# A change to a kernel

A Trainium2 kernel in Tile for eight cores. Each change is traced through the code before it is run; then its result is given, and at the end why.

## The inputs

From the reference program:

~~~python
kernel_name = 'mk_metaformer_d1_conv_nhwc512_r4_25d84a'
~~~

The reference program's inputs, by name, type and shape, before any split over the cores:

~~~text
x: bfloat16 [16, 16, 48, 128]
L0_conv_Wq: bfloat16 [128, 128]
L0_conv_Wk: bfloat16 [128, 128]
L0_conv_Wv: bfloat16 [128, 128]
L0_conv_Wo: bfloat16 [128, 128]
L0_conv_rel_pos_bias: bfloat16 [95, 8]
L0_conv_particle_rel_pos_bias: bfloat16 [31, 8]
L0_ffn_Wg: bfloat16 [128, 8]
L0_ffn_W1: bfloat16 [8, 128, 512]
L0_ffn_b1: bfloat16 [8, 512]
L0_ffn_W2: bfloat16 [8, 512, 128]
L0_ffn_b2: bfloat16 [8, 128]
~~~

## The kernel

This version passes the check below.

~~~python
import math
import concourse.bass as bass
import concourse.tile as tile
from concourse import mybir
from concourse.masks import make_identity
BF = mybir.dt.bfloat16
F32 = mybir.dt.float32
ALU = mybir.AluOpType
ACTF = mybir.ActivationFunctionType
NB = 2
T, N, C = 48, 16, 128
L = T * N
TL, TG = 6, 8
NI = 12
MASK = -1.0e30
def input_shard_spec():
    return {"x": (("core_a", "core_b", "hbm"), None, None, None)}
def kernel(tc: tile.TileContext, ins: dict, outs: list) -> None:
    nc = tc.nc
    x, out = ins["x"], outs[0]
    Wq, Wk, Wv, Wo = (ins["L0_conv_" + n] for n in ("Wq", "Wk", "Wv", "Wo"))
    rel, prel = ins["L0_conv_rel_pos_bias"], ins["L0_conv_particle_rel_pos_bias"]
    Wg, W1, b1, W2, b2 = (ins["L0_ffn_" + n] for n in ("Wg", "W1", "b1", "W2", "b2"))
    from contextlib import ExitStack
    with ExitStack() as ctx:
        const = ctx.enter_context(tc.sbuf_pool(name="const", bufs=1))
        work = ctx.enter_context(tc.sbuf_pool(name="work", bufs=2))
        ppool = ctx.enter_context(tc.sbuf_pool(name="ppool", bufs=6))
        hpool = ctx.enter_context(tc.sbuf_pool(name="hpool", bufs=4))
        ps_big = ctx.enter_context(tc.psum_pool(name="ps_big", bufs=2))
        ps_m = ctx.enter_context(tc.psum_pool(name="ps_m", bufs=1))
        m_count = [0]
        m_tags = [["m0", "m1"]]
        def m_tile(shape, dtype, name):
            m_count[0] += 1
            return ps_m.tile(shape, dtype, name=name, tag=m_tags[0][m_count[0] % len(m_tags[0])])
        halves = [True]
        def mm(out, lhsT, rhs, start=True, stop=True):
            for c0 in ((0, 64) if halves[0] else (0,)):
                c = slice(c0, c0 + 64) if halves[0] else slice(0, 128)
                nc.tensor.matmul(out[c], lhsT=lhsT[:, c], rhs=rhs, start=start, stop=stop, skip_group_check=True)
        def tp(out, in_, ident=None):
            ident = identity if ident is None else ident
            for c0 in ((0, 64) if halves[0] else (0,)):
                c = slice(c0, c0 + 64) if halves[0] else slice(0, 128)
                nc.tensor.transpose(out[c], in_[:, c], ident[:])
        ET = mybir.EngineType
        ctx.enter_context(tc.manual_schedule(engines={ET.PE, ET.Activation, ET.DVE, ET.Pool}))
        X = const.tile([128, NB, L], BF, name="X")
        def load_x(eng, b, c0=0, c1=TL * C):
            eng.dma_start(out=X[:, b, c0:c1], in_=x[b].rearrange("n (tg tl) c -> (n tg) (tl c)", tl=TL)[:, c0:c1])
        wq = const.tile([128, 128], BF, name="wq")
        wk = const.tile([128, 128], BF, name="wk")
        wv = const.tile([128, 128], BF, name="wv")
        Tt = const.tile([128, T, 8], BF, name="Tt")
        Pt = const.tile([128, N, 8], BF, name="Pt")
        ra, pa = rel[:, :], prel[:, :]
        def load_tables(eng, h0):
            eng.dma_start(out=Tt[h0 + 16:h0 + 64].rearrange("p t h -> p (t h)"),
                          in_=bass.AP(ra.tensor, ra.offset, [[8, 48], [1, 384]]))
            eng.dma_start(out=Pt[h0:h0 + 16].rearrange("p t h -> p (t h)"),
                          in_=bass.AP(pa.tensor, pa.offset, [[8, 16], [1, 128]]))
        load_x(nc.sync, 0, 0, 384)
        load_x(nc.sync, 0, 384, 768)
        eps1 = const.tile([128, 1], F32, name="eps1")
        Et = const.tile([128, T], BF, name="Et")
        En = const.tile([128, N], BF, name="En")
        maskc = const.tile([128, 4], F32, name="maskc")
        nc.vector.memset(eps1[:], 1e-6)
        for t_ in (Et, En, maskc):
            nc.vector.memset(t_[:], 1.0)
        warm = const.tile([128, 512], BF, name="warm")
        nc.vector.memset(warm[:], 0.0)
        nc.vector.memset(Tt[:], 0.0)
        nc.vector.memset(Pt[:], 0.0)
        load_tables(nc.sync, 64)
        nc.sync.dma_start(out=wk[:], in_=Wk[:, :])
        nc.sync.dma_start(out=wq[:], in_=Wq[:, :])
        nc.sync.dma_start(out=wv[:], in_=Wv[:, :])
        load_tables(nc.sync, 0)
        load_x(nc.sync, 1)
        woa = const.tile([128, 2, 128], BF, name="woa")
        wg = const.tile([128, 8], BF, name="wg")
        b2r = const.tile([128, 128], BF, name="b2r")
        w1 = const.tile([128, 8, 512], BF, name="w1")
        w1raw = const.tile([128, 8, 512], BF, name="w1raw")
        w1last = const.tile([128, 8, 512], BF, name="w1last")
        w2 = const.tile([128, 32, 128], BF, name="w2")
        w1f = w1[:].rearrange("p e f -> p (e f)")
        def late_loads():
            for a in range(4):
                nc.sync.dma_start(out=woa[32 * a:32 * a + 16, :, :],
                                  in_=Wo[:, :].rearrange("(g a e) c -> a e g c", g=2, a=4)[a])
            nc.sync.dma_start(out=wg[:], in_=Wg[:, :])
            nc.sync.dma_start(out=b2r[0:8], in_=b2[:, :])
            wl = W1[:, 127, :]
            nc.sync.dma_start(out=w1last[:], in_=bass.AP(wl.tensor, wl.offset, [[0, 128], [128 * 512, 8], [1, 512]]))
            for e in range(0, 8, 4):
                nc.sync.dma_start(out=w1raw[:, e:e + 4, :], in_=W1[e:e + 4].rearrange("e d f -> d e f"))
            for e in range(0, 8, 4):
                nc.sync.dma_start(out=w2[:, 4 * e:4 * e + 16, :],
                                  in_=W2[e:e + 4].rearrange("e (i p) d -> p (e i) d", p=128))
        mhalf = const.tile([128, 6], F32, name="mhalf")
        ebase = const.tile([128, 6], F32, name="ebase")
        sel4 = const.tile([128, 4], BF, name="sel4")
        onec = const.tile([128, 1], BF, name="onec")
        for t_ in (sel4, onec):
            nc.vector.memset(t_[:], 1.0)
        nc.vector.memset(b2r[:], 0.0)
        nc.vector.memset(mhalf[:], -0.5)
        nc.vector.memset(ebase[:], math.e)
        ident = identity = const.tile([128, 128], BF, name="ident")
        perm = const.tile([128, 128], BF, name="perm")
        def half_consts(h0):
            hs = slice(h0, h0 + 64)
            nc.gpsimd.affine_select(out=Et[hs], in_=Et[hs], pattern=[[1, T]],
                                    compare_op=ALU.is_equal, fill=0.0, base=-63, channel_multiplier=1)
            nc.gpsimd.affine_select(out=En[hs], in_=En[hs], pattern=[[1, N]],
                                    compare_op=ALU.is_equal, fill=0.0, base=-15, channel_multiplier=1)
        def head_mask(h0):
            m = maskc[h0:h0 + 64]
            nc.gpsimd.affine_select(out=m, in_=m, pattern=[[-16, 4]],
                                    compare_op=ALU.is_ge, fill=0.0, base=0, channel_multiplier=1)
            nc.gpsimd.affine_select(out=m, in_=m, pattern=[[16, 4]],
                                    compare_op=ALU.is_ge, fill=0.0, base=15, channel_multiplier=-1)
        def causal(h0):
            hs = slice(h0, h0 + 64)
            nc.gpsimd.affine_select(out=Tt[hs], in_=Tt[hs], pattern=[[-1, T], [0, 8]],
                                    compare_op=ALU.is_ge, fill=MASK, base=63, channel_multiplier=-1)
        QAt = [const.tile([128, 2, L], BF, name=f"qa{b}") for b in range(NB)]
        QA = [[QAt[b][:, g] for g in range(2)] for b in range(NB)]
        KBt = [const.tile([128, 2, 4, NI, 64], BF, name=f"kb{b}") for b in range(NB)]
        KB = [[KBt[b][:, g] for g in range(2)] for b in range(NB)]
        VB = [const.tile([128, NI, 4, 64], BF, name=f"vb{b}") for b in range(NB)]
        qrows = [slice(0, 64), slice(64, 128)]
        brows = [slice(64, 128), slice(0, 64)]
        def onehot_rows(copy, g, parts=(0, 1)):
            r = brows[g]
            o = QA[0][g][r].rearrange("p (t n) -> p t n", n=N)
            if 0 in parts:
                copy(out=o, in_=Et[r].unsqueeze(2).broadcast_to([64, T, N]))
            if 1 in parts:
                copy(out=o[0:16], in_=En[r][0:16].unsqueeze(1).broadcast_to([16, T, N]))
        def bias_rows(eng, g, i0, ni):
            r = brows[g]
            eng.tensor_tensor(
                out=KB[0][g][r, :, i0:i0 + ni, :].rearrange("p a i (tl n) -> p a (i tl) n", n=N),
                in0=Tt[r, 4 * i0:4 * (i0 + ni), 4 * g:4 * g + 4].rearrange("p t a -> p a t").unsqueeze(3).broadcast_to([64, 4, 4 * ni, N]),
                in1=Pt[r, :, 4 * g:4 * g + 4].rearrange("p n a -> p a n").unsqueeze(2).broadcast_to([64, 4, 4 * ni, N]),
                op=ALU.add)
        def vb_static(b, eng):
            for e_, i0 in zip(eng, (0, 6)):
                e_.memset(VB[b][:, i0:i0 + 6], 0.0)
        def vb_ones(b, eng):
            for a2 in range(2):
                eng.memset(VB[b][64 * a2:64 * a2 + 64, :, :, 32 * a2 + 16:32 * a2 + 17], 1.0)
        def ln_stats(src, tg, nt=TL):
            st = work.tile([128, nt, 6], F32, name="st", tag="st" + tg)
            mv = work.tile([128, nt, 2], F32, name="mv", tag="mv" + tg)
            for tl in range(nt):
                nc.vector.bn_stats(out=st[:, tl, :], in_=src[:, tl, :])
            for tl in range(nt):
                nc.vector.bn_aggr(out=mv[:, tl, :], in_=st[:, tl, :])
            return mv
        def ln_rstd(mv, eps, tg, nt=TL):
            rs = work.tile([128, nt], F32, name="rs", tag="rs" + tg)
            ve = work.tile([128, nt], F32, name="ve", tag="ve" + tg)
            nc.vector.tensor_scalar(out=ve[:], in0=mv[:, :, 1], scalar1=eps, scalar2=None, op0=ALU.add)
            nc.gpsimd.tensor_tensor(out=rs[:], in0=ve[:], in1=mhalf[:, 0:nt], op=ALU.pow)
            return rs
        def ln_apply(src, dst, mv, rs, tls=range(TL)):
            for tl in tls:
                nc.vector.tensor_scalar(out=dst[:, tl, :], in0=src[:, tl, :], scalar1=mv[:, tl, 0:1],
                                        scalar2=rs[:, tl:tl + 1], op0=ALU.subtract, op1=ALU.mult)
        def x_tok(b):
            return X[:, b, :].rearrange("p (tl c) -> p tl c", c=C)
        XT = [const.tile([128, L], BF, name=f"XT{b}") for b in range(NB)]
        kT = [const.tile([128, L], BF, name=f"kT{b}") for b in range(NB)]
        def make_xt(b, xn, after=None):
            pt = m_tile([128, TL, 128], BF, "pt")
            for tl in range(TL):
                tp(pt[:, tl, :], xn[:, tl, :], perm)
            if after is not None:
                after()
            xt_out(b, pt)
        def xt_out(b, pt):
            for h in range(2):
                nc.vector.tensor_copy(
                    XT[b][:].rearrange("c (tg tl n) -> c tl tg n", tl=TL, n=N)[:, :, 4 * h:4 * h + 4],
                    pt[:].rearrange("c tl (tg n) -> c tl tg n", n=N)[:, :, 4 * h:4 * h + 4])
        def proj(b, w, h, out=None):
            p = m_tile([128, 384], F32, "pj") if out is None else out
            mm(p, w, XT[b][:, 384 * h:384 * h + 384])
            return p
        def k_out(b, p, h, c0=0, c1=384):
            nc.vector.tensor_copy(kT[b][:, 384 * h + c0:384 * h + c1], p[:, c0:c1])
        def q_out(b, p, c0, n, g, eng):
            r = qrows[g]
            o, i = QA[b][g][r, c0:c0 + n], p[r, 0:n]
            if eng is nc.scalar:
                nc.scalar.mul(out=o, in_=i, mul=0.25)
            else:
                nc.vector.tensor_scalar(out=o, in0=i, scalar1=0.25, scalar2=None, op0=ALU.mult)
        def k_blocks(b, g, i0, ni, src=None, eng=nc.vector):
            r = qrows[g]
            for ua in range(4):
                src = kT[b] if src is None else src
                eng.tensor_scalar(out=KB[b][g][r, ua, i0:i0 + ni, :],
                                  in0=src[r, 64 * i0:64 * (i0 + ni)].rearrange("p (i k) -> p i k", k=64),
                                  scalar1=maskc[r, ua:ua + 1], scalar2=None, op0=ALU.mult)
        def v_proj(b, i0):
            pv = m_tile([128, 6, 4, 16], F32, "pv")
            for i in range(6):
                for a2 in range(2):
                    nc.tensor.matmul(pv[64 * a2:64 * a2 + 64, i], lhsT=XT[b][:, 64 * (i0 + i):64 * (i0 + i) + 64],
                                     rhs=wv[:].rearrange("c (p a e) -> c a p e", a=2, e=16)[:, a2],
                                     start=(i == 0), stop=(i == 5), skip_group_check=True)
            for a2 in range(2):
                r = slice(64 * a2, 64 * a2 + 64)
                nc.vector.tensor_copy(VB[b][r, i0:i0 + 6, :, 32 * a2:32 * a2 + 16], pv[r])
        last_exp = [None]
        NOSYNC = mybir.DependencyInfo(mybir.DependencyClass.NoSync, mybir.DependencyReason.DATA)
        pieces = []
        pos = 0
        for i in range(NI):
            for u in range(2):
                q = 64 * i
                while q < L:
                    n = min(512 - pos % 512, (512 if q < 512 else L) - q)
                    pieces.append((pos, n, i, u, q))
                    pos += n
                    q += n
        total = pos
        first_k, last_k = {}, {}
        ptiles = []
        for t0 in range(0, total, 1024):
            mine = [pc for pc in pieces if t0 <= pc[0] < t0 + 1024]
            lists = [[pc for pc in mine if pc[3] == u] for u in range(2)]
            av = []
            while any(lists):
                av += [l.pop(0) for l in lists if l]
            ptiles.append((t0, min(1024, total - t0), mine, av))
        for tile_ in ptiles:
            for pc in tile_[3]:
                key = (pc[3], pc[4] >= 512)
                first_k.setdefault(key, pc)
                last_k[key] = pc
        lo_end = max(j for j, t_ in enumerate(ptiles) for pc in t_[3] if pc[4] < 512)
        def s_step(b, g, tile_):
            t0, w, mine, _ = tile_
            S = ps_big.tile([128, 1024], F32, name="S", tag="big")
            P = ppool.tile([128, 1024], BF, name="P")
            for (p, n, i, u, q) in mine:
                for a2 in range(2):
                    rows = slice(64 * a2, 64 * a2 + 64)
                    nc.tensor.matmul(S[rows, p - t0:p - t0 + n], lhsT=KB[b][g][:, 2 * u + a2, i, :],
                                     rhs=QA[b][g][:, q:q + n], start=True, stop=True)
            last_exp[0] = nc.scalar.activation(out=P[:, :w], in_=S[:, :w], func=ACTF.Exp)
            return P
        def av_step(b, g, tile_, P, accs):
            t0, w, _, av = tile_
            for pc in av:
                p, n, i, u, q = pc
                hi = q >= 512
                q0 = q - 512 * hi
                nc.tensor.matmul(accs[hi][64 * u:64 * u + 64, q0:q0 + n], lhsT=VB[b][:, i, 2 * g + u, :],
                                     rhs=P[:, p - t0:p - t0 + n], start=first_k[(u, hi)] is pc,
                                     stop=last_k[(u, hi)] is pc, skip_group_check=True)
        YSt = [const.tile([128, 2, L], BF, name=f"ys{b}") for b in range(NB)]
        YS = [[YSt[b][:, g] for g in range(2)] for b in range(NB)]
        def attention_stream(order, stages, ps_acc):
            slots = [(b, g, j) for (b, g) in order for j in range(len(ptiles))]
            accs = {}
            pend = []
            def flush():
                b, g, j, P = pend.pop(0)
                if j == 0:
                    accs[(b, g)] = [ps_acc.tile([128, 512], F32, name="accL", tag="accL")[:],
                                    ps_acc.tile([128, 256], F32, name="accH", tag="accH")[:]]
                a = accs[(b, g)]
                av_step(b, g, ptiles[j], P, a)
                if j == lo_end:
                    nc.vector.tensor_copy(YS[b][g][:, 0:512], a[0])
                if j == len(ptiles) - 1:
                    nc.vector.tensor_copy(YS[b][g][:, 512:768], a[1])
            for k, (b, g, j) in enumerate(slots):
                P = s_step(b, g, ptiles[j])
                pend.append((b, g, j, P))
                while len(pend) > (2 if k > 5 else 3) and not (pend[0][2] == 0 and len(pend) == 3 and k > 5):
                    flush()
                for f in stages.get(k, ()):
                    f()
            while pend:
                flush()
        flag = const.tile([1, NB], mybir.dt.int32, name="flag")
        okc = const.tile([128, NB], F32, name="okc")
        okb = const.tile([128, NB], BF, name="okb")
        SAFE = float(48 * 128)
        def check(b, lt):
            lf = lt[:].rearrange("p g j a -> p (g j a)")
            ge = work.tile([128, 48], F32, name="ge")
            nc.vector.tensor_scalar(out=ge[:], in0=lf, scalar1=1e-25, scalar2=None, op0=ALU.is_ge)
            ok = work.tile([128, 48], F32, name="ok")
            nc.vector.scalar_tensor_tensor(out=ok[:], in0=lf, scalar=1e30, in1=ge[:],
                                           op0=ALU.is_le, op1=ALU.mult, accum_out=okc[:, b:b + 1])
            nc.vector.tensor_copy(okb[:, b:b + 1], okc[:, b:b + 1])
        def count_bad(b):
            pc = m_tile([64, 1], F32, "pc")
            nc.tensor.matmul(pc[:], lhsT=okb[:, b:b + 1].broadcast_to([128, 64]), rhs=onec[:], start=True, stop=True)
            nc.vector.tensor_scalar(out=flag[:, b:b + 1], in0=pc[0:1], scalar1=-1.0, scalar2=SAFE, op0=ALU.mult, op1=ALU.add)
        selh = const.tile([4, 4, 64], BF, name="selh")
        def make_selh():
            nc.gpsimd.memset(selh[:], 1.0)
            nc.gpsimd.affine_select(out=selh[:], in_=selh[:], pattern=[[-1, 4], [0, 64]], compare_op=ALU.is_equal,
                                    fill=0.0, base=0, channel_multiplier=1)
        def attention_with_max(b, s_tile, acc_tile):
            kg = w1raw[:, 0:6, :].rearrange("p e f -> p (e f)").rearrange("p (a i k) -> p a i k", a=4, i=NI)
            vg = w1last[:, 0:3, :].rearrange("p e f -> p (e f)").rearrange("p (i g k) -> p i g k", i=NI, g=1)
            qg = w1last[:, 3:5, :].rearrange("p e f -> p (e f)")[:, 0:L].unsqueeze(1)
            with tc.For_i(0, 2, 1) as g:
                nc.vector.tensor_copy(qg, QAt[b][:, bass.ds(g, 1), :])
                nc.vector.tensor_copy(kg.rearrange("p a i k -> p (a i k)").unsqueeze(1),
                                      KBt[b][:].rearrange("p g a i k -> p g (a i k)")[:, bass.ds(g, 1), :])
                nc.vector.tensor_copy(vg, VB[b][:].rearrange("p i (g u) k -> p i g (u k)", u=2)[:, :, bass.ds(g, 1), :])
                mx = const.tile([128, 6, 4], F32, name="mx", tag="mx")
                nc.vector.memset(mx[:], -3.0e38)
                with tc.For_i(0, NI, 1) as i:
                    for j in range(6):
                        sp = s_tile([128, 4, 64], F32, "sp")
                        nc.tensor.matmul(sp[:], lhsT=qg[:, 0, 128 * j:128 * j + 128],
                                         rhs=kg[:, :, bass.ds(i, 1), :].rearrange("p a i k -> p a (i k)"),
                                         start=True, stop=True)
                        m1 = work.tile([128, 4], F32, name="m1")
                        nc.vector.tensor_reduce(out=m1[:], in_=sp[:], axis=mybir.AxisListType.X, op=ALU.max)
                        nc.vector.tensor_tensor(out=mx[:, j, :], in0=mx[:, j, :], in1=m1[:], op=ALU.max)
                nm = work.tile([128, 6, 4], BF, name="nm")
                nc.vector.tensor_scalar(out=nm[:], in0=mx[:], scalar1=-1.0, scalar2=None, op0=ALU.mult)
                pn = s_tile([4, L], BF, "pn")
                for j in range(6):
                    nc.tensor.transpose(pn[:, 128 * j:128 * j + 128], nm[:, j, :], ident[:])
                nmt = const.tile([4, L], BF, name="nmt", tag="nmt")
                nc.vector.tensor_copy(nmt[:], pn[:])
                ya = const.tile([128, L], F32, name="ya", tag="ya")
                nc.vector.memset(ya[:], 0.0)
                with tc.For_i(0, NI, 1) as i:
                    kbi = work.tile([128, 4, 64], BF, name="kbi")
                    nc.vector.tensor_copy(kbi[:], kg[:, :, bass.ds(i, 1), :].rearrange("p a i k -> p a (i k)"))
                    vbi = work.tile([128, 128], BF, name="vbi")
                    nc.vector.tensor_copy(vbi[:], vg[:, bass.ds(i, 1), 0, :].rearrange("p i k -> p (i k)"))
                    for q0 in (0, 384):
                        acc = acc_tile([128, 512], F32, "gacc")
                        for u in range(2):
                            S = s_tile([128, 512], F32, "fS")
                            P = work.tile([128, 384], BF, name="fP")
                            SS = work.tile([128, 384], F32, name="fSS")
                            nc.tensor.matmul(S[:, 0:384], lhsT=kbi[:, 2 * u:2 * u + 2, :].rearrange("p a k -> p (a k)"),
                                             rhs=qg[:, 0, q0:q0 + 384], start=True, stop=False)
                            nc.tensor.matmul(S[:, 0:384], lhsT=selh[:, 2 * u:2 * u + 2, :].rearrange("p a k -> p (a k)"),
                                             rhs=nmt[:, q0:q0 + 384], start=False, stop=True)
                            nc.vector.tensor_copy(SS[:], S[:, 0:384])
                            nc.scalar.activation(out=P[:], in_=SS[:], func=ACTF.Exp)
                            nc.tensor.matmul(acc[64 * u:64 * u + 64, 0:384], lhsT=vbi[:, 64 * u:64 * u + 64],
                                             rhs=P[:], start=True, stop=True, skip_group_check=True)
                        nc.vector.tensor_tensor(out=ya[:, q0:q0 + 384], in0=ya[:, q0:q0 + 384], in1=acc[:, 0:384], op=ALU.add)
                nc.vector.tensor_copy(YSt[b][:, bass.ds(g, 1), :].rearrange("p g l -> p (g l)"), ya[:])
        X1B = const.tile([128, NB, TL, C], F32, name="X1B")
        b2b = const.tile([128, 128], F32, name="b2b")
        two = const.tile([128, 128], BF, name="two")
        def b2_sum():
            pb2 = m_tile([128, 128], F32, "pb2")
            mm(pb2, two, b2r[:])
            nc.vector.tensor_copy(b2b[:], pb2[:])
        def fold_w1(e):
            nc.gpsimd.tensor_tensor(out=w1[:, e, :], in0=w1raw[:, e, :], in1=w1last[:, e, :], op=ALU.subtract)
            if e == 7:
                nc.sync.dma_start(out=w1[127:128], in_=b1[:, :].unsqueeze(0))
        tiles = [(b, tl) for b in range(NB) for tl in range(TL)]
        sizes = [4, 4, 2, 1, 1]
        chunks = [tiles[sum(sizes[:k]):sum(sizes[:k + 1])] for k in range(len(sizes))]
        XA = [const.tile([128, C], F32, name=f"xa{h}") for h in range(2)]
        WT = [const.tile([128, 2, n, 128], BF, name=f"wt{c}") for c, n in enumerate(sizes)]
        RXs = [const.tile([128, 2, 6, 4, 32], BF, name=f"rx{b}") for b in range(NB)]
        Rs = {}
        def normalizers(b, s_tile=m_tile):
            lt = s_tile([128, 2, 6, 4], F32, "lt")
            for g in range(2):
                for j in range(6):
                    mm(lt[:, g, j, :], YS[b][g][:, 128 * j:128 * j + 128], sel4[:])
            check(b, lt)
            R = work.tile([128, 2, 6, 4], BF, name="R")
            with nc.allow_low_precision("softmax normalizer in bf16"):
                nc.vector.reciprocal(out=R[:], in_=lt[:])
            Rs[b] = R
        def spread(b):
            for g in range(2):
                nc.vector.tensor_copy(RXs[b][:, g], Rs[b][:, g].unsqueeze(3).broadcast_to([128, 6, 4, 32]))
        def fallback(b, s_tile, acc_tile):
            bad = nc.values_load(flag[0:1, b:b + 1], min_val=0, max_val=int(SAFE))
            with tc.If(bad > 0, preferred_fallthrough_block=False):
                was, halves[0] = halves[0], False
                attention_with_max(b, s_tile, acc_tile)
                normalizers(b, s_tile)
                spread(b)
                halves[0] = was
                if b == 1:
                    nc.scalar.activation(out=junk[:, 1:2], in_=eps1[:], func=ACTF.Gelu)
        onesr = const.tile([1, 1024], BF, name="onesr")
        def ones_rows():
            for c, n in enumerate(sizes):
                nc.sync.dma_start(out=WT[c][127:128].rearrange("p k j t -> p (k j t)"), in_=onesr[:, 0:256 * n])
        YN = [[const.tile([128, L], BF, name=f"yn{b}{g}") for g in range(2)] for b in range(NB)]
        def post_norm(b, waits):
            waits = iter(waits)
            for g in range(2):
                for j0 in (0, 3):
                    rb = m_tile([128, 384], F32, "rb")
                    for j in range(3):
                        mm(rb[:, 128 * j:128 * j + 128], RXs[b][:, g, j0 + j].rearrange("p a e -> p (a e)"), ident[:])
                    cs = slice(128 * j0, 128 * j0 + 384)
                    hv = lambda ap: ap.rearrange("p (tg tl n) -> p tg tl n", tl=TL, n=N)
                    nc.vector.tensor_tensor(
                        out=YN[b][g][:].rearrange("p (tl n tg) -> p tg tl n", tl=TL, n=N)[:, 4 * (j0 // 3):4 * (j0 // 3) + 4],
                        in0=hv(YS[b][g][:, cs]), in1=hv(rb[:]), op=ALU.mult)
                    yield next(waits)
        def post_tiles(b, tl0, nt, on_act):
            X1 = work.tile([128, nt, C], F32, name="X1")
            for t0 in range(0, nt, 2):
                po = m_tile([128, 2, C], F32, "po")
                for j in range(2):
                    for g in range(2):
                        mm(po[:, j, :], YN[b][g][:, 128 * (tl0 + t0 + j):128 * (tl0 + t0 + j) + 128], woa[:, g, :],
                           start=g == 0, stop=g == 1)
                nc.vector.tensor_tensor(out=X1[:, t0:t0 + 2, :],
                                        in0=X[:, b, :].rearrange("p (tl c) -> p tl c", c=C)[:, tl0 + t0:tl0 + t0 + 2, :],
                                        in1=po[:], op=ALU.add)
                if t0 + 2 < nt:
                    yield 1
            mv = ln_stats(X1, "b", nt)
            rs = ln_rstd(mv, 1e-5, "b", nt)
            nc.gpsimd.tensor_tensor(out=X1B[:, b, tl0:tl0 + nt], in0=X1[:],
                                    in1=b2b[:].unsqueeze(1).broadcast_to([128, nt, C]), op=ALU.add)
            yield 3
            xn2 = work.tile([128, nt, C], BF, name="xn2")
            ln_apply(X1, xn2, mv, rs, range(nt))
            yield 2 if nt > 2 else 1
            pt = m_tile([128, nt, 128], BF, "pt2")
            for j in range(nt):
                tp(pt[:, j, :], xn2[:, j, :])
            XT2 = work.tile([128, nt, 128], BF, name="XT2")
            nc.vector.tensor_copy(XT2[:], pt[:])
            yield 1
            pg = m_tile([128, nt, 8], F32, "pg")
            for j in range(nt):
                mm(pg[:, j, :], XT2[:, j, :], wg[:])
            m8 = work.tile([128, nt, 8], F32, name="m8")
            for j in range(nt):
                nc.vector.max(out=m8[:, j, :], in_=pg[:, j, :])
            d = work.tile([128, nt], F32, name="d")
            nc.vector.tensor_tensor(out=d[:], in0=m8[:, :, 1], in1=m8[:, :, 0], op=ALU.subtract)
            e = work.tile([128, nt], F32, name="e")
            if on_act:
                nc.scalar.activation(out=e[:], in_=d[:], func=ACTF.Exp)
            else:
                nc.gpsimd.tensor_tensor(out=e[:], in0=ebase[:, 0:nt], in1=d[:], op=ALU.pow)
                yield 2
            pp = work.tile([128, nt], F32, name="pp")
            nc.vector.tensor_scalar(out=d[:], in0=e[:], scalar1=1.0, scalar2=None, op0=ALU.add)
            nc.vector.reciprocal(out=pp[:], in_=d[:])
            wx = work.tile([128, nt, C], BF, name="wx")
            for j in range(nt):
                nc.vector.tensor_scalar(out=wx[:, j, :], in0=xn2[:, j, :], scalar1=pp[:, j:j + 1], scalar2=None, op0=ALU.mult)
            yield 2 if nt > 2 else 1
            pw = m_tile([128, nt, 128], BF, "pw")
            for j in range(nt):
                tp(pw[:, j, :], wx[:, j, :])
            last2 = (b, tl0) == (1, 4)
            if last2:
                for h in range(2):
                    q = slice(64 * h, 64 * h + 64)
                    w0, w1_ = (WT[3 + h][0:127, k, 0, :].rearrange("p (t q) -> p t q", t=2) for k in range(2))
                    nc.vector.tensor_copy(w0, pw[0:127, :, q])
                    nc.vector.tensor_tensor(out=w1_, in0=XT2[0:127, :, q], in1=w0, op=ALU.subtract)
                    for t in range(2):
                        nc.gpsimd.tensor_copy(XA[h][64 * t:64 * t + 64], X1B[q, b, 4 + t, :])
            for c, ch in enumerate(chunks):
                js = [j for j, (bb, tl) in enumerate(ch) if bb == b and tl0 <= tl < tl0 + nt]
                if js and not last2:
                    j, n, o = js[0], len(js), ch[js[0]][1] - tl0
                    nc.vector.tensor_copy(WT[c][0:127, 0, j:j + n, :], pw[0:127, o:o + n, :])
                    nc.vector.tensor_tensor(out=WT[c][0:127, 1, j:j + n, :], in0=XT2[0:127, o:o + n, :],
                                            in1=WT[c][0:127, 0, j:j + n, :], op=ALU.subtract)
            yield 1
        def chain(*gens):
            for g_ in gens:
                yield from g_
        def stepper(gen):
            wait = [0]
            def step():
                if wait[0] > 0:
                    wait[0] -= 1
                if wait[0] == 0:
                    wait[0] = next(gen, 10 ** 9)
            return step
        def out_chunk(c, acc):
            ch, nt = chunks[c], sizes[c]
            if c >= 3:
                return out_half(c - 3, acc)
            runs = []
            for j, (b, tl) in enumerate(ch):
                if runs and runs[-1][1] == b:
                    runs[-1][3] += 1
                else:
                    runs.append([j, b, tl, 1])
            O = const.tile([128, nt, C], BF, name=f"O{c}")
            for j, b, tl, n in runs:
                nc.vector.tensor_tensor(out=O[:, j:j + n, :], in0=acc[:, j:j + n, :],
                                        in1=X1B[:, b, tl:tl + n, :], op=ALU.add)
            every = const.tile([128, 8, nt, C], BF, name=f"every{c}")
            ev = every[:].rearrange("p r j c -> p r (j c)")
            with tc.collective(replica_groups=[list(range(8))], shared_outs=[every[:]], sems=1) as cc:
                (recv,) = cc.sems
                cc.remote_dma_broadcast_einops(ev, O[:].rearrange("p j c -> p (j c)"), remote_sem=recv, repeat="R p f -> S p R f")
                cc.wait_inc(recv, 16, acquire=[every[:]])
            for j, b, tl, n in runs:
                ov = out[:, :, :, :].rearrange("(r b) n (tg tl) c -> b (n tg) r tl c", b=2, tl=TL)[b]
                nc.sync.dma_start(out=ov[:, :, tl:tl + n, :].rearrange("p r tl c -> p r (tl c)"),
                                  in_=every[:, :, j:j + n, :].rearrange("p r j c -> p r (j c)"))
        def out_half(h, acc):
            O = const.tile([128, C], BF, name=f"Oh{h}")
            nc.vector.tensor_tensor(out=O[:], in0=acc[:, 0, :], in1=XA[h][:], op=ALU.add)
            every = const.tile([64, 8, 2, C], BF, name=f"everyh{h}")
            ev = every[:].rearrange("p r t c -> p r (t c)")
            with tc.collective(replica_groups=[list(range(8))], shared_outs=[every[:]], sems=1) as cc:
                (recv,) = cc.sems
                cc.remote_dma_broadcast_einops(ev, O[:], remote_sem=recv, repeat="R (t p) f -> S p R (t f)", sizes={"t": 2})
                cc.wait_inc(recv, 16, acquire=[every[:]])
            ov = out[:, :, :, :].rearrange("(r b) n (tg tl) c -> b (n tg) r tl c", b=2, tl=TL)[1]
            nc.sync.dma_start(out=ov[64 * h:64 * h + 64, :, 4:6, :].rearrange("p r tl c -> p r (tl c)"), in_=ev)
        K_CHECK = 13
        LAG = 4
        def ffn_stream(pre_check, guard, stages, ps_g):
            units = []
            for c, nt in enumerate(sizes):
                steps = [4 // nt] * (8 * nt)
                if c == len(sizes) - 1:
                    steps[-1:] = [2, 1, 1]
                h0 = 0
                for nh in steps:
                    units.append((c, h0, nh))
                    h0 += nh
            accs = {}
            Hs, HSs = {}, {}
            def front(k, slot):
                c, h0, nh = units[k]
                nt = sizes[c]
                pool, tag = (ps_g, "g") if slot % 3 == 2 else (ps_big, "big")
                G = pool.tile([128, nh, 2, nt * 128], F32, name="G", tag=tag)
                wv_ = WT[c][:].rearrange("p k j t -> p (k j t)")
                for h in range(nh):
                    gv = G[:, h].rearrange("p k t -> p (k t)")
                    for q in range(0, 256 * nt, 512):
                        q1 = min(q + 512, 256 * nt)
                        nc.tensor.matmul(gv[:, q:q1], lhsT=w1f[:, 128 * (h0 + h):128 * (h0 + h) + 128],
                                         rhs=wv_[:, q:q1], start=True, stop=True, skip_group_check=True)
                return nc.scalar.activation(out=Hs[k][:], in_=G[:], func=ACTF.Gelu)
            def middle(k):
                if k == len(units) - 1:
                    return
                nc.vector.tensor_tensor(out=HSs[k][:], in0=Hs[k][:, :, 0, :], in1=Hs[k][:, :, 1, :], op=ALU.add)
            def back(k):
                c, h0, nh = units[k]
                nt = sizes[c]
                for h in range(nh):
                    for j in range(nt):
                        ht = h0 + h
                        cs = slice(128 * j, 128 * j + 128)
                        terms = [Hs[k][:, h, 0, cs], Hs[k][:, h, 1, cs]] if k == len(units) - 1 else [HSs[k][:, h, cs]]
                        for i, t in enumerate(terms):
                            nc.tensor.matmul(accs[c][:, j, :], lhsT=t, rhs=w2[:, ht, :], start=(ht == 0 and j == 0),
                                             stop=(ht == 31 and j == nt - 1 and i == len(terms) - 1), skip_group_check=True)
            def tile_h(k):
                c, h0, nh = units[k]
                return hpool.tile([128, nh, 2, sizes[c] * 128], BF, name="H", tag="H")
            def tile_hs(k):
                c, h0, nh = units[k]
                return hpool.tile([128, nh, sizes[c] * 128], BF, name="HS", tag="HS")
            n = len(units)
            for k in range(n + LAG):
                if k < n:
                    Hs[k] = tile_h(k)
                    gi = front(k, k)
                    if k == 0:
                        tc.add_manual_dep(gi.ins, last_exp[0].ins.name, NOSYNC, reason="one table switch")
                if 0 <= k - 2 < n:
                    HSs[k - 2] = tile_hs(k - 2)
                    middle(k - 2)
                if 0 <= k - LAG < n:
                    c, h0, nh = units[k - LAG]
                    if h0 == 0:
                        accs[c] = ps_m.tile([128, sizes[c], 128], F32, name="facc", tag="m1" if c in (0, 1, 3) else "m0")
                    back(k - LAG)
                    if h0 + nh == 32:
                        out_chunk(c, accs[c])
                if k < len(pre_check):
                    pre_check[k]()
                if k == K_CHECK:
                    guard()
                for k0, step in stages:
                    if k >= k0:
                        step()
        junk = work.tile([128, 2], F32, name="junk")
        nc.scalar.activation(out=junk[:, 0:1], in_=eps1[:], func=ACTF.Sqrt)
        half_consts(64)
        half_consts(0)
        head_mask(0)
        nc.gpsimd.memset(perm[:], 1.0)
        nc.gpsimd.affine_select(out=perm[:].rearrange("p (tg n) -> p tg n", n=N), in_=perm[:].rearrange("p (tg n) -> p tg n", n=N),
                                pattern=[[-1, TG], [-8, N]], compare_op=ALU.is_equal, fill=0.0, base=0, channel_multiplier=1)
        vb_static(0, (nc.vector, nc.gpsimd))
        causal(64)
        bias_rows(nc.gpsimd, 0, 0, 4)
        att = tc.psum_pool(name="ps_acc", bufs=1)
        ps_acc = att.__enter__()
        fill_ps = ps_big.tile([128, 256], F32, name="fill", tag="big")
        def warm_up(k, n=256):
            for _ in range(k):
                nc.tensor.matmul(fill_ps[:, 0:n], lhsT=warm[:, 0:128], rhs=warm[:, 0:n], start=True, stop=True)
        warm_up(76, 72)
        onehot_rows(nc.scalar.copy, 0)
        onehot_rows(nc.vector.tensor_copy, 1, (0,))
        xn0 = work.tile([128, TL, C], BF, name="xn", tag="xn")
        sd0 = work.tile([128, TL], F32, name="sd0")
        rs0 = work.tile([128, TL], F32, name="rs0")
        nm0 = work.tile([128, 2], F32, name="nm0")
        mv0 = []
        for h in range(2):
            hs = slice(3 * h, 3 * h + 3)
            mv0.append(ln_stats(x_tok(0)[:, hs], f"0{h}", 3))
            nc.scalar.activation(out=sd0[:, hs], in_=mv0[h][:, :, 1], func=ACTF.Sqrt, bias=eps1[:, 0:1])
        for h in range(2):
            hs = slice(3 * h, 3 * h + 3)
            last = 3 * h + 2
            nc.vector.reciprocal(out=rs0[:, hs], in_=sd0[:, hs])
            nc.vector.scalar_tensor_tensor(out=nm0[:, h:h + 1], in0=mv0[h][:, 2, 0:1], scalar=-1.0,
                                           in1=rs0[:, last:last + 1], op0=ALU.mult, op1=ALU.mult)
            for tl in (3 * h, 3 * h + 1):
                nc.vector.tensor_scalar(out=xn0[:, tl, :], in0=x_tok(0)[:, tl, :], scalar1=mv0[h][:, tl - 3 * h, 0:1],
                                        scalar2=rs0[:, tl:tl + 1], op0=ALU.subtract, op1=ALU.mult)
            nc.scalar.activation(out=xn0[:, last, :], in_=x_tok(0)[:, last, :], func=ACTF.Identity,
                                 scale=rs0[:, last:last + 1], bias=nm0[:, h:h + 1])
        nc.scalar.activation(out=junk[:, 1:2], in_=eps1[:], func=ACTF.Exp)
        onehot_rows(nc.vector.tensor_copy, 1, (1,))
        vb_ones(0, nc.vector)
        make_xt(0, xn0, after=lambda: warm_up(1))
        pq0 = ps_acc.tile([128, 384], F32, name="pq0", tag="accL")
        pq1 = ps_acc.tile([128, 384], F32, name="pq1", tag="accH")
        proj(0, wq, 0, out=pq0)
        pk0 = proj(0, wk, 0)
        proj(0, wq, 1, out=pq1)
        pk1 = proj(0, wk, 1)
        warm_up(2)
        k_blocks(0, 0, 0, 2, src=pk0)
        q_out(0, pq0, 0, 384, 0, nc.scalar)
        q_out(0, pq1, 384, 384, 0, nc.scalar)
        q_out(0, pq1, 384, 384, 1, nc.scalar)
        k_out(0, pk0, 0)
        bias_rows(nc.gpsimd, 0, 4, 3)
        bias_rows(nc.gpsimd, 0, 7, 3)
        bias_rows(nc.gpsimd, 0, 10, 2)
        head_mask(64)
        causal(0)
        for i0 in (6, 9):
            bias_rows(nc.gpsimd, 1, i0, 3)
        nc.gpsimd.memset(woa[:], 0.0)
        late_loads()
        def static_b1():
            for g in range(2):
                nc.sync.dma_start(out=QA[1][g][brows[g]], in_=QA[0][g][brows[g]])
                nc.sync.dma_start(out=KB[1][g][brows[g]], in_=KB[0][g][brows[g]])
        def pool_consts():
            nc.gpsimd.memset(ident[:], 1.0)
            nc.gpsimd.affine_select(out=ident[:], in_=ident[:], pattern=[[-1, 128]], compare_op=ALU.is_equal,
                                    fill=0.0, base=0, channel_multiplier=1)
            nc.gpsimd.affine_select(out=sel4[:], in_=sel4[:], pattern=[[-32, 4]],
                                    compare_op=ALU.is_equal, fill=0.0, base=-16, channel_multiplier=1)
            nc.gpsimd.memset(two[:], 2.0)
            nc.gpsimd.memset(onesr[:], 1.0)
            make_selh()
        st = {}
        def b1_xn(tls):
            if "xn" not in st:
                st["xn"] = work.tile([128, TL, C], BF, name="xn", tag="xn")
            ln_apply(x_tok(1), st["xn"], st["mv"], st["rs"], tls)
        def b1_xt(h):
            if h == 0:
                st["pt"] = m_tile([128, TL, 128], BF, "pt")
            for tl in range(3 * h, 3 * h + 3):
                tp(st["pt"][:, tl, :], st["xn"][:, tl, :], perm)
            if h == 1:
                xt_out(1, st["pt"])
        def b1_stats():
            mv = ln_stats(x_tok(1), "a")
            st.update(mv=mv, rs=ln_rstd(mv, 1e-6, "a"))
        def b1_q(h):
            p = proj(1, wq, h)
            for g in range(2):
                q_out(1, p, 384 * h, 384, g, nc.vector)
        step0 = stepper(chain(post_norm(0, (1, 1, 1, 2)), post_tiles(0, 0, 4, True)))
        slots = {
            0: [lambda: k_blocks(0, 0, 2, 4), lambda: q_out(0, pq0, 0, 384, 1, nc.vector)],
            1: [lambda: v_proj(0, 0)],
            2: [lambda: k_out(0, pk1, 1), lambda: k_blocks(0, 0, 6, 6)],
            3: [lambda: v_proj(0, 6)],
            4: [lambda: bias_rows(nc.vector, 1, 0, 3), lambda: k_blocks(0, 1, 0, 3)],
            5: [b1_stats, pool_consts, lambda: (vb_static(1, (nc.gpsimd, nc.gpsimd)), vb_ones(1, nc.gpsimd))],
            6: [lambda: bias_rows(nc.vector, 1, 3, 3), lambda: k_blocks(0, 1, 3, 3)],
            8: [lambda: b1_xn(range(0, 3))],
            9: [lambda: b1_xn(range(3, 6))],
            11: [lambda: b1_xt(0)],
            12: [lambda: b1_xt(1), lambda: k_blocks(0, 1, 6, 6), static_b1, ones_rows],
            13: [lambda: k_out(1, proj(1, wk, 0), 0), lambda: k_blocks(1, 0, 0, 6)],
            14: [lambda: k_out(1, proj(1, wk, 1), 1), lambda: k_blocks(1, 0, 6, 6, eng=nc.gpsimd)],
            15: [lambda: b1_q(0)],
            16: [lambda: b1_q(1)],
            18: [lambda: v_proj(1, 0)],
            19: [lambda: v_proj(1, 6)],
            20: [b2_sum],
        }
        for e in range(8):
            slots.setdefault(20 + e, []).append(lambda e=e: fold_w1(e))
        slots.setdefault(22, []).append(lambda: normalizers(0))
        slots.setdefault(23, []).extend([lambda: count_bad(0), lambda: spread(0)])
        def tagged(pool, tag):
            return lambda shape, dtype, name: pool.tile(shape, dtype, name=name, tag=tag)
        slots.setdefault(24, []).append(lambda: fallback(0, tagged(ps_m, "m1"), tagged(ps_m, "m0")))
        for k in range(25, 40):
            slots.setdefault(k, []).append(step0)
        slots[27].append(lambda: k_blocks(1, 1, 0, 6))
        slots[28].append(lambda: k_blocks(1, 1, 6, 6))
        attention_stream([(0, 0), (0, 1), (1, 0), (1, 1)], slots, ps_acc)
        att.__exit__(None, None, None)
        for _ in range(12):
            step0()
        halves[0] = False
        m_tags[0] = ["m0"]
        ps_g = ctx.enter_context(tc.psum_pool(name="ps_g", bufs=1))
        step1 = stepper(chain(post_norm(1, (1, 1, 1, 1)), *[post_tiles(1, t0, 2, False) for t0 in (0, 2, 4)]))
        ffn_stream([lambda: None] * 9 + [lambda: normalizers(1), lambda: None, lambda: None, lambda: (count_bad(1), spread(1))],
                   lambda: fallback(1, tagged(ps_m, "m0"), tagged(ps_g, "g")), [(3, stepper(post_tiles(0, 4, 2, False))), (K_CHECK + 1, step1)], ps_g)
~~~

## The check

Each version is built for the chip and then run in the instruction-level simulator with its race detector on. The run must end, and the outputs must be finite and agree with the reference within bounds. A version can fail by a data race, a semaphore race, a deadlock, NaN or inf, wrong values, a read of memory that it has not written, or a refusal by the build. The simulator fills memory that was never written with NaN and refuses most reads of bytes that still belong to an earlier tile. Tile gives a tile its slot at its first write; tiles of one tag take their slots in the order in which the code first writes them, while other ready work may be reordered; a deadlock over slots is found when the kernel is built.

## Change 1, to the kernel above

~~~diff
--- before.py
+++ after.py
@@ -26,9 +26,11 @@
         const = ctx.enter_context(tc.sbuf_pool(name="const", bufs=1))
         work = ctx.enter_context(tc.sbuf_pool(name="work", bufs=2))
         ppool = ctx.enter_context(tc.sbuf_pool(name="ppool", bufs=6))
-        hpool = ctx.enter_context(tc.sbuf_pool(name="hpool", bufs=4))
-        ps_big = ctx.enter_context(tc.psum_pool(name="ps_big", bufs=2))
+        hpool = ctx.enter_context(tc.sbuf_pool(name="hpool", bufs=3))
+        spool = ctx.enter_context(tc.sbuf_pool(name="spool", bufs=4))
         ps_m = ctx.enter_context(tc.psum_pool(name="ps_m", bufs=1))
+        big = tc.psum_pool(name="ps_big", bufs=2)
+        ps_big = big.__enter__()
         m_count = [0]
         m_tags = [["m0", "m1"]]
         def m_tile(shape, dtype, name):
@@ -375,7 +377,7 @@
             if e == 7:
                 nc.sync.dma_start(out=w1[127:128], in_=b1[:, :].unsqueeze(0))
         tiles = [(b, tl) for b in range(NB) for tl in range(TL)]
-        sizes = [4, 4, 2, 1, 1]
+        sizes = [3, 3, 3, 1, 1, 1]
         chunks = [tiles[sum(sizes[:k]):sum(sizes[:k + 1])] for k in range(len(sizes))]
         XA = [const.tile([128, C], F32, name=f"xa{h}") for h in range(2)]
         WT = [const.tile([128, 2, n, 128], BF, name=f"wt{c}") for c, n in enumerate(sizes)]
@@ -439,7 +441,7 @@
             rs = ln_rstd(mv, 1e-5, "b", nt)
             nc.gpsimd.tensor_tensor(out=X1B[:, b, tl0:tl0 + nt], in0=X1[:],
                                     in1=b2b[:].unsqueeze(1).broadcast_to([128, nt, C]), op=ALU.add)
-            yield 3
+            yield 3 if on_act else 2
             xn2 = work.tile([128, nt, C], BF, name="xn2")
             ln_apply(X1, xn2, mv, rs, range(nt))
             yield 2 if nt > 2 else 1
@@ -477,7 +479,7 @@
             if last2:
                 for h in range(2):
                     q = slice(64 * h, 64 * h + 64)
-                    w0, w1_ = (WT[3 + h][0:127, k, 0, :].rearrange("p (t q) -> p t q", t=2) for k in range(2))
+                    w0, w1_ = (WT[4 + h][0:127, k, 0, :].rearrange("p (t q) -> p t q", t=2) for k in range(2))
                     nc.vector.tensor_copy(w0, pw[0:127, :, q])
                     nc.vector.tensor_tensor(out=w1_, in0=XT2[0:127, :, q], in1=w0, op=ALU.subtract)
                     for t in range(2):
@@ -503,8 +505,8 @@
             return step
         def out_chunk(c, acc):
             ch, nt = chunks[c], sizes[c]
-            if c >= 3:
-                return out_half(c - 3, acc)
+            if c >= 4:
+                return out_half(c - 4, acc)
             runs = []
             for j, (b, tl) in enumerate(ch):
                 if runs and runs[-1][1] == b:
@@ -536,71 +538,60 @@
                 cc.wait_inc(recv, 16, acquire=[every[:]])
             ov = out[:, :, :, :].rearrange("(r b) n (tg tl) c -> b (n tg) r tl c", b=2, tl=TL)[1]
             nc.sync.dma_start(out=ov[64 * h:64 * h + 64, :, 4:6, :].rearrange("p r tl c -> p r (tl c)"), in_=ev)
-        K_CHECK = 13
-        LAG = 4
-        def ffn_stream(pre_check, guard, stages, ps_g):
+        K_CHECK = 10
+        LAG = 3
+        def ffn_stream(pre_check, guard, stages, pools):
             units = []
-            for c, nt in enumerate(sizes):
-                steps = [4 // nt] * (8 * nt)
-                if c == len(sizes) - 1:
-                    steps[-1:] = [2, 1, 1]
-                h0 = 0
-                for nh in steps:
-                    units.append((c, h0, nh))
-                    h0 += nh
+            for cs, counts in (((0, 1, 2), [1, 1, 1] + [2] * 46 + [1]), ((3, 4, 5), [6] * 15 + [3, 2, 1])):
+                segs = [(c, h) for c in cs for h in range(32)]
+                assert sum(counts) == len(segs)
+                for n in counts:
+                    units.append(segs[:n])
+                    segs = segs[n:]
+            n = len(units)
             accs = {}
             Hs, HSs = {}, {}
-            def front(k, slot):
-                c, h0, nh = units[k]
-                nt = sizes[c]
-                pool, tag = (ps_g, "g") if slot % 3 == 2 else (ps_big, "big")
-                G = pool.tile([128, nh, 2, nt * 128], F32, name="G", tag=tag)
-                wv_ = WT[c][:].rearrange("p k j t -> p (k j t)")
-                for h in range(nh):
-                    gv = G[:, h].rearrange("p k t -> p (k t)")
-                    for q in range(0, 256 * nt, 512):
-                        q1 = min(q + 512, 256 * nt)
-                        nc.tensor.matmul(gv[:, q:q1], lhsT=w1f[:, 128 * (h0 + h):128 * (h0 + h) + 128],
-                                         rhs=wv_[:, q:q1], start=True, stop=True, skip_group_check=True)
+            def front(k):
+                nt = sizes[units[k][0][0]]
+                w = 256 * nt
+                G = pools(k)([128, len(units[k]), 2, nt * 128], F32, "G")
+                gv = G[:].rearrange("p h k t -> p (h k t)")
+                for i, (c, h) in enumerate(units[k]):
+                    wv_ = WT[c][:].rearrange("p k j t -> p (k j t)")
+                    q = w * i
+                    while q < w * (i + 1):
+                        q1 = min(512 * (q // 512 + 1), w * (i + 1))
+                        nc.tensor.matmul(gv[:, q:q1], lhsT=w1f[:, 128 * h:128 * h + 128],
+                                         rhs=wv_[:, q - w * i:q1 - w * i], start=True, stop=True, skip_group_check=True)
+                        q = q1
                 return nc.scalar.activation(out=Hs[k][:], in_=G[:], func=ACTF.Gelu)
             def middle(k):
-                if k == len(units) - 1:
-                    return
-                nc.vector.tensor_tensor(out=HSs[k][:], in0=Hs[k][:, :, 0, :], in1=Hs[k][:, :, 1, :], op=ALU.add)
+                if k < n - 1:
+                    nc.vector.tensor_tensor(out=HSs[k][:], in0=Hs[k][:, :, 0, :], in1=Hs[k][:, :, 1, :], op=ALU.add)
             def back(k):
-                c, h0, nh = units[k]
-                nt = sizes[c]
-                for h in range(nh):
+                for s_, (c, h) in enumerate(units[k]):
+                    nt = sizes[c]
+                    if h == 0:
+                        accs[c] = ps_m.tile([128, nt, 128], F32, name="facc", tag="m1" if c in (0, 1, 3, 5) else "m0")
                     for j in range(nt):
-                        ht = h0 + h
                         cs = slice(128 * j, 128 * j + 128)
-                        terms = [Hs[k][:, h, 0, cs], Hs[k][:, h, 1, cs]] if k == len(units) - 1 else [HSs[k][:, h, cs]]
+                        terms = [Hs[k][:, s_, 0, cs], Hs[k][:, s_, 1, cs]] if k == n - 1 else [HSs[k][:, s_, cs]]
                         for i, t in enumerate(terms):
-                            nc.tensor.matmul(accs[c][:, j, :], lhsT=t, rhs=w2[:, ht, :], start=(ht == 0 and j == 0),
-                                             stop=(ht == 31 and j == nt - 1 and i == len(terms) - 1), skip_group_check=True)
-            def tile_h(k):
-                c, h0, nh = units[k]
-                return hpool.tile([128, nh, 2, sizes[c] * 128], BF, name="H", tag="H")
-            def tile_hs(k):
-                c, h0, nh = units[k]
-                return hpool.tile([128, nh, sizes[c] * 128], BF, name="HS", tag="HS")
-            n = len(units)
+                            nc.tensor.matmul(accs[c][:, j, :], lhsT=t, rhs=w2[:, h, :], start=(h == 0 and j == 0),
+                                             stop=(h == 31 and j == nt - 1 and i == len(terms) - 1), skip_group_check=True)
+                    if h == 31:
+                        out_chunk(c, accs[c])
             for k in range(n + LAG):
                 if k < n:
-                    Hs[k] = tile_h(k)
-                    gi = front(k, k)
+                    Hs[k] = hpool.tile([128, len(units[k]), 2, sizes[units[k][0][0]] * 128], BF, name="H", tag="H")
+                    gi = front(k)
                     if k == 0:
                         tc.add_manual_dep(gi.ins, last_exp[0].ins.name, NOSYNC, reason="one table switch")
                 if 0 <= k - 2 < n:
-                    HSs[k - 2] = tile_hs(k - 2)
+                    HSs[k - 2] = spool.tile([128, len(units[k - 2]), sizes[units[k - 2][0][0]] * 128], BF, name="HS", tag="HS")
                     middle(k - 2)
                 if 0 <= k - LAG < n:
-                    c, h0, nh = units[k - LAG]
-                    if h0 == 0:
-                        accs[c] = ps_m.tile([128, sizes[c], 128], F32, name="facc", tag="m1" if c in (0, 1, 3) else "m0")
                     back(k - LAG)
-                    if h0 + nh == 32:
-                        out_chunk(c, accs[c])
                 if k < len(pre_check):
                     pre_check[k]()
                 if k == K_CHECK:
@@ -743,7 +734,18 @@
             step0()
         halves[0] = False
         m_tags[0] = ["m0"]
-        ps_g = ctx.enter_context(tc.psum_pool(name="ps_g", bufs=1))
+        gpools = [tc.psum_pool(name="ps_g", bufs=1)]
+        ps_g = gpools[0].__enter__()
+        ps_6 = []
+        def g_tile(k):
+            if k < 3:
+                return tagged(ps_g, "g") if k == 2 else tagged(ps_big, "big")
+            if not ps_6:
+                gpools[0].__exit__(None, None, None)
+                big.__exit__(None, None, None)
+                ps_6.append(ctx.enter_context(tc.psum_pool(name="ps_6", bufs=2)))
+            return tagged(ps_6[0], "g6")
         step1 = stepper(chain(post_norm(1, (1, 1, 1, 1)), *[post_tiles(1, t0, 2, False) for t0 in (0, 2, 4)]))
-        ffn_stream([lambda: None] * 9 + [lambda: normalizers(1), lambda: None, lambda: None, lambda: (count_bad(1), spread(1))],
-                   lambda: fallback(1, tagged(ps_m, "m0"), tagged(ps_g, "g")), [(3, stepper(post_tiles(0, 4, 2, False))), (K_CHECK + 1, step1)], ps_g)
+        ffn_stream([lambda: None] * 7 + [lambda: normalizers(1), lambda: None, lambda: (count_bad(1), spread(1))],
+                   lambda: fallback(1, tagged(ps_m, "m0"), g_tile(K_CHECK)),
+                   [(3, stepper(post_tiles(0, 4, 2, False))), (K_CHECK + 1, step1)], g_tile)
~~~

### Trace

1. Hunks in order.
 - Pools: `hpool` goes to 3 buffers, a new `spool` has 4, and `ps_m` is opened before `big`, which is now entered by hand.
 - `sizes` becomes [3, 3, 3, 1, 1, 1], which changes `chunks`, `WT`, `O` and `every`.
 - The `post_tiles` yield after the statistics becomes 2 when `on_act` is false.
 - The half tiles move to `WT[4 + h]`, and `out_half` starts at c = 4.
 - `K_CHECK` becomes 10 and `LAG` 3. Units become lists of (chunk, h) segments, and each accumulator is allocated inside `back` under tag m0 or m1.
 - `g_tile` uses `ps_big` and `ps_g` for k < 3, then closes both and opens `ps_6` with two buffers.
 - `pre_check` is shortened: `normalizers(1)` at k = 7, `count_bad(1)` and `spread(1)` at k = 9.

2. PSUM space. `ps_m` holds m0 and m1, one bank each. `ps_big` holds two tiles of 1024 fp32, four banks. `ps_acc` takes two banks and is exited before `ps_g` opens. For k < 3, G is 1·2·384 = 768 fp32, two banks. In `ps_6`, G is 2·2·384 = 1536 fp32 or 6·2·128 = 1536, three banks, twice. 2 + 6 = 8 banks, which fits. The closing order is `ps_g` then `big`, last opened first, with `ps_m` below them.

3. SBUF growth. Before: H 2048·4 plus HS 1024·4 = 12288 bytes. After: H 3072·3 plus HS 1536·4 = 15360. The `every` tiles still sum to ten token tiles and `WT` to twelve. Growth is 3 KiB.

4. Do the counts fit? First group: 3 + 92 + 1 = 96 segments in 50 units. Second: 90 + 6 = 96 in 18 units. The assert holds and n = 68. For k = 3..48, unit k holds segments 2k−3 and 2k−2.

5. Does a front matmul cross a bank? With nt = 3, w = 768: i = 0 gives 0–512 and 512–768; i = 1 gives 768–1024 and 1024–1536, with rhs columns 0–256 and 256–768. With nt = 1 each piece is 256 wide, inside one bank. Two `start=True` matmuls in one bank clear only each other's written bits; the Trainium skill's PSUM page says the data stays, and none of these outputs is accumulated onto. `q1 = min(512 * (q // 512 + 1), w * (i + 1))` closes it. The Gelu reads three banks in one instruction, which the skill's advanced page permits.

6. H and HS slots. H[k] is read by `middle` at iteration k + 2, and H[k+3] takes its slot one iteration later. HS[k] is written at k + 2 and read at k + 3, with four slots. The last unit has no HS write, and `back` reads H directly through `terms`. No cycle there.

7. Is WT written before it is read?
 - `post_tiles(0, 0, 4)` fills WT[0] and WT[1] slot 0 during `step0`, before the stream.
 - `post_tiles(0, 4, 2)` starts at k = 3 and runs at 3, 5, 6, 7, 9, 10, so WT[1] is full at 10. Segment 32 (chunk 1, h 0) is in unit 17.
 - WT[2] needs (1,0), (1,1) and (1,2). Segment 64 satisfies 2k−2 = 64, so its front is at k = 33.

8. When does `step1` act? It is called once per iteration from k = 11 (`K_CHECK + 1`).
 - `post_norm(1, (1, 1, 1, 1))` runs at 11, 12, 13, 14.
 - `post_tiles(1, 0, 2)` begins at 15 with `po` and the statistics, `yield 2`; 17 xn2, 18 `pt2`, 19 `pg` and pow, `yield 2`; 21 wx, 22 `pw` and the WT writes.
 - `post_tiles(1, 2, 2)`: 23, 25, 26, 27, 29, 30. WT[2] and WT[3] are complete at 30, before the front at 33.
 - `post_tiles(1, 4, 2)`: 31 `po`, 33 xn2, 34 `pt2`, 35 `pg`, 37 wx, 38 `pw`.

9. Which slot does `pw` of the last pair use? `m_tags[0] = ["m0"]` holds during the stream, and `ps_m` has `bufs=1`, so every `m_tile` uses the single m0 slot. Does an accumulator hold m0 at k = 38? In `back`, `tag="m1" if c in (0, 1, 3, 5) else "m0"` gives chunk 2 the tag m0. Its h = 0 segment is in unit 33, whose `back` runs at iteration 33 + 3 = 36. So `accs[2]` is first written at 36, after `pg` (k = 35) and before `pw` (k = 38).

10. When is `accs[2]` released? Its last segment is 95, in unit 49, whose `back` runs at iteration 52. `out_chunk(2, ...)` then reads the accumulator. The release waits for all of those accessors. Seventeen iterations, 36 to 52, keep m0 occupied.

11. Can `pw` simply wait? At iteration 38 the code issues `tp(pw[:, j, :], wx[:, j, :])` on TensorE. Those transposes need m0, hence the completion of chunk 2's matmuls from iterations 39 to 52 on the same engine. The schedule is pinned by `tc.manual_schedule(engines={ET.PE, ET.Activation, ET.DVE, ET.Pool})`, so the later matmuls stand behind the waiting transposes. If TensorE work could be moved up, VectorE closes the same cycle: the `last2` copies read `pw` at iteration 38, and the HS adds that chunk 2's later `back` calls need are written on VectorE at iteration 39 and after. First writes within a tag go in code order, so `pw` cannot take m0 before `accs[2]` either.

12. Cross-check of the step count against the earlier version. There `step1` starts at 14, the three groups begin at 18, 27 and 36, and the last `pw` is at 44. Chunk 2 began at unit 64 and its accumulator at iteration 68, so m0 was free of later `m_tile` uses. The new units pack two segments each, which brings that accumulator forward to 36, while the shortened yield brings `pw` only to 38. The margin is two iterations short.

13. Remaining places. `accs[1]` takes m1 in iteration 20, right after `out_chunk(0)` reads `accs[0]` in the same `back`; the reader precedes the new writer in code order, so nothing waits backwards. The guard at k = 10 follows `count_bad(1)` at 9, which follows `normalizers(1)` at 7, so `flag` and `okb` are written first. Its tiles of 512 fp32 fit a g6 slot. `WT[4 + h]` indexes chunks 4 and 5, each one tile wide, and `out_half(c - 4, acc)` matches.

14. Weighing. PSUM space, bank shapes, the order of WT writes and the SBUF slots hold. The certain fault is the m0 cycle: `accs[2]` takes the slot at iteration 36, `pw` of the last pair asks for it at 38, and its release needs work queued behind `pw`. It does not depend on data or timing, so the forecast is a slot deadlock found while the kernel is built.

Verdict before the run: it deadlocks (chance of passing: 4 in 100).

### Result

The version deadlocked.

~~~text
concourse.bass_interp.DeadlockException: Deadlock detected!
Tile pw_2600 (needed by I-2601, InstMatmult from kernel.py::48) is waiting for a slot of tag 'm0' of pool 'ps_m' (bufs=1); all of that tag's slots are held by facc_2560.
If the tiles on a line above must be live at the same time, raise bufs= for their tag or give some of them another tag.
Core 0, ins I-2602, InstMatmult from kernel.py::48 deadlocked waiting for instruction I-2601, InstMatmult from kernel.py::48 to start in instruction I-2602
Core 0, ins I-2603, InstTensorCopy from kernel.py::483 deadlocked waiting for instruction I-2602, InstMatmult from kernel.py::48 to complete in instruction I-2603
Core 0, ins I-2603, InstTensorCopy from kernel.py::483 deadlocked waiting for instruction I-2601, InstMatmult from kernel.py::48 to complete in instruction I-2603
Core 0, ins I-2604, InstTensorTensor from kernel.py::484 deadlocked waiting for instruction I-2603, InstTensorCopy from kernel.py::483 to complete in instruction I-2604
Core 0, ins I-2607, InstTensorCopy from kernel.py::483 deadlocked waiting for instruction I-2603, InstTensorCopy from kernel.py::483 to start in instruction I-2607
Core 0, ins I-2607, InstTensorCopy from kernel.py::483 deadlocked waiting for instruction I-2604, InstTensorTensor from kernel.py::484 to start in instruction I-2607
Core 0, ins I-2608, InstTensorTensor from kernel.py::484 deadlocked waiting for instruction I-2607, InstTensorCopy from kernel.py::483 to complete in instruction I-2608
Core 0, ins I-2613, InstMatmult from kernel.py::564 deadlocked waiting for
~~~

## Trying a fix

Steps 9 to 11 found this fault. `pw_2600` waits for tag m0 of `ps_m` (bufs=1), held by `facc_2560`, chunk 2's accumulator. A repair must keep chunk 2 off m0. Tag m1 suits: unit 33 ends chunk 1, `out_chunk(1)` included, before chunk 2 begins.

~~~diff
--- before.py
+++ after.py
@@ -573,5 +573,5 @@
                     nt = sizes[c]
                     if h == 0:
-                        accs[c] = ps_m.tile([128, nt, 128], F32, name="facc", tag="m1" if c in (0, 1, 3, 5) else "m0")
+                        accs[c] = ps_m.tile([128, nt, 128], F32, name="facc", tag="m1" if c in (0, 1, 2, 4) else "m0")
                     for j in range(nt):
                         cs = slice(128 * j, 128 * j + 128)
~~~

Chunks 0, 1, 2 and 4 take m1 in turn, each after its predecessor's reader. Chunk 3 first takes m0 at iteration 53, long after `pw` at 38, and chunk 5 follows chunk 3. No bank is added. TensorE now waits at iteration 36 for the VectorE add of `out_chunk(1)`, which needs only earlier work, as at iteration 20. What remains is a second fault hidden behind the deadlock, perhaps in the change from `ps_big` to `ps_6`. Chance of passing: 87 in 100.

The patched version passed the check.

The run confirms that the retagging cures the deadlock, and the check found no second fault behind it; the patched version was not run on a chip. It gives up one overlap: `accs[2]` waits until `out_chunk(1)` has read `accs[1]`. "A repair must keep chunk 2 off m0" is too strong: issuing the last `pw` by iteration 35 would also break the cycle.

## Why change 1 failed

The deciding rule comes from the code and the text of the check: one slot per tag, first writes in code order, and an engine order pinned by `tc.manual_schedule`. Before the change the last `pw` came at iteration 44 and `accs[2]` at 68, so m0 had no later `m_tile` use when an accumulator took it.

On a chip. The build stops while the instructions are being ordered, so no program exists and nothing reaches a chip.

The trace in hindsight. Steps 9 to 11 decided it, and they hold.

Step 12 is false in one number. "The margin is two iterations short" should read three: `back` runs before the stages within an iteration, so `pw` had to come by iteration 35. The step also credits the move of `pw` from 44 to 38 to the shortened yield alone; the yield gives three of those six iterations, and the lower `K_CHECK` gives the other three. It likewise credits the move of `accs[2]` from 68 to 36 to the packing alone; one of those 32 iterations comes from `LAG` going from 4 to 3.

Counts that recompute as written include 96 segments in 50 units, unit 33 holding segments 63 and 64, and the 3 KiB growth. The passing run of the patched version settles, for the check, the doubts on space, bank shapes and the `accs[1]` slot.

To carry over. When a change alters chunk sizes, packing or stage delays in a software pipeline, recompute for each tag whose slots several stages share the iteration of every first write and last read, since an accumulator moved earlier can hold a slot that a side stage still needs.
